# A change to a kernel

A Trainium2 kernel in Tile. Each change is traced through the code before it is run; then its result is given, and at the end why.

## The inputs

The reference program's inputs, by name, type and shape:

~~~text
L0_attn_u: float32 [2, 1024, 1024]
L0_attn_Lambda_ri: float32 [64, 2]
L0_attn_p_ri: float32 [64, 2]
L0_attn_q_ri: float32 [64, 2]
L0_attn_Vc_ri: float32 [64, 64, 2]
L0_attn_Ct_ri: float32 [1, 64, 2]
L0_attn_Bp: float32 [64, 1]
L0_attn_D: float32 [1]
L0_attn_log_step: float32 [1]
L0_ffn_gate_qweight: int32 [128, 2752]
L0_ffn_gate_scales: float32 [8, 2752]
L0_ffn_gate_qzeros: int32 [8, 344]
L0_ffn_gate_g_idx: int32 [1024]
L0_ffn_up_qweight: int32 [128, 2752]
L0_ffn_up_scales: float32 [8, 2752]
L0_ffn_up_qzeros: int32 [8, 344]
L0_ffn_up_g_idx: int32 [1024]
L0_ffn_down_qweight: int32 [344, 1024]
L0_ffn_down_scales: float32 [21, 1024]
L0_ffn_down_qzeros: int32 [21, 128]
L0_ffn_down_g_idx: int32 [2752]
~~~

## The kernel

This version passes the check below. Parts that the changes do not touch are left out, as marked.

~~~python
import math
from contextlib import ExitStack
import concourse.bass as bass
import concourse.tile as tile
from concourse import mybir
from concourse.masks import make_identity
from concourse._compat import with_exitstack
F32 = mybir.dt.float32
BF16 = mybir.dt.bfloat16
I32 = mybir.dt.int32
U8 = mybir.dt.uint8
F32R = mybir.dt.float32r
AF = mybir.ActivationFunctionType
ALU = mybir.AluOpType
AX = mybir.AxisListType
PSUM = bass.MemoryType.PSUM
DRAM = bass.MemoryType.DRAM
P = 128
HID = 1024
INTER = 2752
TOK = 2048
TB = 512
NT = TB // P
NC = HID // P
NF = (INTER + P - 1) // P
GK = 8
GD = 21
TW = 6
WIDE = INTER // P
HALF = INTER - WIDE * P
WAVES = [list(range(3 * w, 3 * w + 3)) for w in range(5)] + [[15, 16], [17, 18], [19, 20]]
STEPS = [(w, g) for w in range(len(WAVES)) for g in range(GK)]
NH = HID // 512
NST = 64
EPS = 1e-5
# ... lines 36 to 38 left out
ROUND = 12582912.0
def width(f):
    return min(P, INTER - f * P)
@with_exitstack
def macaron_s4_kernel(
# ... lines 44 to 57 left out
    gate_idx,
    up_qw,
    up_s,
    up_qz,
    up_idx,
    down_qw,
    down_s,
    down_qz,
    down_idx,
    c_rows,
    c_half,
    c_dft,
    c_eight,
    c_shift,
    c_row,
    out,
):
    nc = tc.nc
    u = u.flatten_outer_dims()
    out = out.flatten_outer_dims()
    const = ctx.enter_context(tc.tile_pool(name="const", bufs=1))
    small = ctx.enter_context(tc.tile_pool(name="small", bufs=2))
    xpool = ctx.enter_context(tc.tile_pool(name="x", bufs=10))
    xtpool = ctx.enter_context(tc.tile_pool(name="xT", bufs=2))
    hpool = ctx.enter_context(tc.tile_pool(name="h", bufs=2 * NF))
    wpool = ctx.enter_context(tc.tile_pool(name="w", bufs=6))
    gpool = ctx.enter_context(tc.tile_pool(name="g", bufs=2))
    ypool = ctx.enter_context(tc.tile_pool(name="y", bufs=4))
    apool = ctx.enter_context(tc.tile_pool(name="acc", bufs=6, space=PSUM))
    ppool = ctx.enter_context(tc.tile_pool(name="ps", bufs=2, space=PSUM))
    dpool = ctx.enter_context(tc.tile_pool(name="dram", bufs=1, space=DRAM))
    def bank(name):
        return ppool.tile([P, 512], F32, tag="ps", name=name)
    def acc(name):
        return apool.tile([P, 512], F32, tag="acc", name=name)
    def t4(name):
        return xpool.tile([P, HID], F32, tag="x", name=name)
    def t2(name, dt=F32):
        return hpool.tile([P, 512], dt, tag="h", name=name)
    ident = const.tile([P, P], F32, tag="ident", name="ident")
    make_identity(nc, ident)
    row_t = const.tile([P, 1], F32, tag="row", name="row_t")
    shift_t = const.tile([P, 1], I32, tag="shift", name="shift_t")
    x = {}
    ln = {}
    def load_x(b, src):
        x[b] = []
        for t in range(NT):
            xt = t4(f"x_{b}_{t}")
            nc.sync.dma_start(xt, src[t])
            x[b].append(xt)
    def rows_of(dram, b):
        return [dram[bass.ds(b * TB + t * P, P), :] for t in range(NT)]
    def moments(b, k, then=None):
        name = f"{b}_{k}"
        stats = small.tile([P, NT, 2, 6], F32, tag="stats", name=f"stats_{name}")
        mv = small.tile([P, NT, 2], F32, tag="mv", name=f"mv_{name}")
        for t in range(NT):
            for i in range(2):
                nc.vector.bn_stats(stats[:, t, i, :], x[b][t][:, bass.ts(i, 512)])
            nc.vector.bn_aggr(mv[:, t, :], stats[:, t, :, :].rearrange("p a s -> p (a s)"))
            if then:
                then(t, mv[:, t, 0:1])
        ve = small.tile([P, NT], F32, tag="ve", name=f"ve_{name}")
        nc.vector.tensor_scalar(ve, mv[:, :, 1], EPS, None, ALU.add)
        r = small.tile([P, NT], F32, tag="r", name=f"r_{name}")
        half = small.tile([P, NT], I32, tag="half", name=f"half_{name}")
        nc.vector.tensor_scalar(half, ve.bitcast(I32), 1, None, ALU.logical_shift_right)
        nc.vector.tensor_scalar(
            r.bitcast(I32), half, -1.0, float(0x5F3759DF), ALU.mult, ALU.add
        )
        ln[b] = (mv, ve, r)
    def deviations(b, k, sign=1.0):
        mv, ve, r = ln.pop(b)
        e = small.tile([P, NT], F32, tag="e", name=f"e_{b}_{k}")
        for three in (3.0, 12.0, 768.0):
            nc.vector.tensor_tensor(e, r, r, ALU.mult)
            nc.vector.tensor_tensor(e, e, ve, ALU.mult)
            nc.vector.scalar_tensor_tensor(r, e, three, r, ALU.subtract, ALU.mult)
        nc.vector.tensor_scalar(r, r, -sign / 8192, None, ALU.mult)
        for t in range(NT):
            ln[b, t] = (mv[:, t, 0:1], r[:, t : t + 1], k)
    def normalized(b, t):
        m, r, k = ln[b, t]
        n = t4(f"xn_{b}_{k}_{t}")
        nc.vector.tensor_scalar(n, x[b][t], m, r, ALU.subtract, ALU.mult)
        return n
    def turned(n, half, name, bank=bank):
        ps = bank(name)
        for k in range(4):
            nc.tensor.transpose(ps[:, bass.ts(k, P)], n[:, bass.ts(4 * half + k, P)], ident)
        return ps.rearrange("p (c t) -> p c t", c=4)
    pieces = {}
    def turn(b, t, n, half, bank=bank):
        k = ln[b, t][2]
        if b not in pieces:
            pieces[b] = [
                xtpool.tile([P, NC, TB], F32R, tag="xT", name=f"xT{w}_{b}_{k}") for w in ("h", "l")
            ]
        hi, lo = (a[:, 4 * half : 4 * half + 4, bass.ts(t, P)] for a in pieces[b])
        ps = turned(n, half, f"pt_{b}_{k}_{t}_{half}", bank)
        nc.scalar.copy(hi, ps)
        nc.vector.tensor_tensor(lo, ps, hi.bitcast(F32), ALU.subtract)
    def warm():
        ps = bank("warm")
        for _ in range(32):
            nc.tensor.transpose(ps[:, :P], ident, ident)
    UNITS = 2 * WIDE + 1
    rat = const.tile([P, UNITS, GK], F32, tag="rat", name="rat")
    ratd = const.tile([P, NC, GD], F32, tag="ratd", name="ratd")
    s_gu = const.tile([P, UNITS, GK], F32, tag="s_gu", name="s_gu")
    s_dn = const.tile([P, NC, GD], F32, tag="s_dn", name="s_dn")
    z_dram = dpool.tile([2 * GK, INTER], BF16, tag="z", name="z_dram")
    zd_dram = dpool.tile([GD, HID], BF16, tag="zd", name="zd_dram")
    ok = const.tile([P, 8], F32, tag="ok", name="ok")
    flag = const.tile([1, 1], I32, tag="flag", name="flag")
    SEG = 8
    SEGD = 4
    def zero_points():
        n, nd = INTER // 8 // SEG, HID // 8 // SEGD
        z = t2("zq").bitcast(I32)[:, : n + nd]
        nc.gpsimd.memset(z, 0)
        for i, src in enumerate((gate_qz, up_qz)):
            own = slice(GK * SEG * i, GK * SEG * (i + 1))
            nc.scalar.dma_start(z[own, :n], src.rearrange("g (s n) -> (g s) n", s=SEG))
        nc.scalar.dma_start(z[: GD * SEGD, n:], down_qz.rearrange("g (s n) -> (g s) n", s=SEGD))
        zi = t4("zi").bitcast(I32)[:, : 8 * (n + nd)]
        for k in range(8):
            nc.vector.tensor_scalar(
                zi.rearrange("p (a k) -> p k a", k=8)[:, k, :],
                z,
                4 * k,
                15,
                ALU.logical_shift_right,
                ALU.bitwise_and,
            )
        tab = t2("ztab").bitcast(BF16)[:, : 8 * (n + nd)]
        nc.vector.tensor_scalar(tab, zi, 1.0, None, ALU.add)
        nc.scalar.dma_start(z_dram.rearrange("g (s n) -> (g s) n", s=SEG), tab[:, : 8 * n])
        nc.scalar.dma_start(
            zd_dram.rearrange("g (s n) -> (g s) n", s=SEGD), tab[: GD * SEGD, 8 * n :]
        )
    def inverse(inv, s, name):
        sq = t2(f"sq_{name}")[:, : s.shape[1]]
        nc.vector.tensor_tensor(sq, s, s, ALU.mult)
        nc.vector.scalar_tensor_tensor(inv, sq, 2.0**-60, s, ALU.is_lt, ALU.add)
        nc.vector.reciprocal(inv, inv)
    def scales(k0, k1, queue=nc.sync):
        n = k1 - k0
        row = t4(f"srow_{k0}")
        for m, src in enumerate((gate_s, up_s)):
            queue.dma_start(row[m * GK : (m + 1) * GK, : n * P], src[:, k0 * P : k1 * P])
        ps = bank(f"ps_s{k0}")
        u0, u1 = 2 * k0, 2 * k1
        for k in range(n):
            nc.tensor.transpose(
                ps[:, bass.ts(k, 2 * GK)], row[: 2 * GK, bass.ts(k, P)], ident[: 2 * GK, : 2 * GK]
            )
        if k1 == WIDE:
            row = t2("srow_half")
            for m, src in enumerate((gate_s, up_s)):
                queue.dma_start(row[:GK, m * HALF : (m + 1) * HALF], src[:, WIDE * P :])
            nc.tensor.transpose(ps[:, bass.ts(2 * n, GK)], row[:GK, :P], ident[:GK, :GK])
            u1 = UNITS
        s = s_gu[:, u0:u1]
        flat = lambda a: a.rearrange("p u g -> p (u g)")
        nc.vector.tensor_copy(flat(s), ps[:, : (u1 - u0) * GK])
        inv = t2(f"inv_{k0}")[:, : (u1 - u0) * GK]
        inverse(inv, flat(s), k0)
        own = rat[:, u0:u1]
        inv = inv.rearrange("p (u g) -> p u g", g=GK)
        nc.vector.tensor_tensor(own[:, :, : GK - 1], s[:, :, : GK - 1], inv[:, :, 1:], ALU.mult)
        nc.vector.tensor_copy(own[:, :, GK - 1 :], s[:, :, GK - 1 :])
    def scales_down():
        ps = bank("ps_d")
        for i in range(2):
            row = t2(f"drow_{i}")
            nc.sync.dma_start(row[:GD], down_s[:, bass.ts(i, 512)])
            for k in range(4):
                nc.tensor.transpose(
                    ps[:, bass.ts(4 * i + k, GD)], row[:GD, bass.ts(k, P)], ident[:GD, :GD]
                )
        n = NC * GD
        flat = s_dn.rearrange("p c g -> p (c g)")
        nc.vector.tensor_copy(flat, ps[:, :n])
        inv = t2("inv_d")[:, :n]
        inverse(inv, flat, "d")
        inv = inv.rearrange("p (c g) -> p c g", c=NC)
# ... lines 246 to 249 left out
    def in_range(s, col):
        n = s.shape[1]
        sq = t2(f"rs_{col}")[:, :n]
        nc.vector.tensor_tensor(sq, s, s, ALU.mult)
        for k, (op, lim) in enumerate(((ALU.is_ge, 2.0**-60), (ALU.is_le, 2.0**60))):
            t = t2(f"rg_{col}_{k}")[:, :n]
            nc.vector.tensor_scalar(t, sq, lim, None, op)
            nc.vector.tensor_reduce(ok[:, col + k : col + k + 1], t, AX.X, ALU.min)
    def in_order():
        nc.gpsimd.memset(ok, 1.0)
        in_range(s_gu.rearrange("p u g -> p (u g)"), 0)
        in_range(s_dn.rearrange("p c g -> p (c g)"), 2)
        ix = t4("ix")
        for dst, src, o in ((row_t, c_row, HID - 2), (shift_t.bitcast(F32), c_shift.bitcast(F32), HID - 1)):
            nc.sync.dma_start(ix[:, o : o + 1], src)
# ... lines 265 to 271 left out
        nc.sync.dma_start(raw[full : full + 1, 2, : INTER - full * P], down_idx[full * P :].unsqueeze(0))
        f = t4("ixf")[:32, : 3 * P].rearrange("p (i k) -> p i k", i=3)
        nc.vector.tensor_copy(f, raw)
        nc.vector.tensor_scalar(f, f, float(GD - 1), None, ALU.min)
        want = small.tile([32, 1], F32, tag="want", name="want")
# ... lines 277 to 282 left out
        all_ok = small.tile([P, 1], F32, tag="all_ok", name="all_ok")
        nc.vector.tensor_reduce(all_ok, ok[:, 0:6], AX.X, ALU.min)
        ps = bank("ps_ok")
        nc.tensor.matmul(ps[:1, :1], all_ok, ok[:, 6:7], start=True, stop=True)
        nc.vector.tensor_scalar(flag, ps[:1, :1], P - 0.5, None, ALU.is_lt)
    def units(w):
        got = [2 * f + i for i in range(2) for f in WAVES[w]]
        return got + [2 * WIDE] * (w == len(WAVES) - 1)
    width_of = lambda w: len(units(w)) * P
    w_q = [
        dpool.tile([HID, width_of(w)], F32, tag=f"wq{w}", name=f"wq{w}") for w in range(len(WAVES))
    ]
    wd_q = [dpool.tile([INTER, 512], F32, tag=f"wdq{a}", name=f"wdq{a}") for a in range(NH)]
    def columns(w):
        f0, f1 = WAVES[w][0], WAVES[w][-1] + 1
        got = [(i, f0 * P, f1 * P) for i in range(2)]
        if w == len(WAVES) - 1:
            got += [(i, WIDE * P, INTER) for i in range(2)]
        o = 0
        for i, lo, hi in got:
            yield slice(o, o + hi - lo), i, lo, hi
            o += hi - lo
    packed = {}
    NIBBLES = 0x0F0F0F0F
    def fetch(w):
        raw = t4(f"raw_{w}").bitcast(I32)[:, : width_of(w)]
        for own, i, lo, hi in columns(w):
            nc.sync.dma_start(raw[:, own], (gate_qw, up_qw)[i][:, lo:hi])
        packed[w] = [raw, None]
    def fetch_zeros(w):
        z = t4(f"z_{w}").bitcast(BF16)[:, : width_of(w)]
        for own, i, lo, hi in columns(w):
            src = z_dram[GK * i : GK * i + GK, lo:hi]
            nc.sync.dma_start(z[:, own], src.unsqueeze(1).to_broadcast([GK, 16, hi - lo]))
        packed[w][1] = z
    def bytes_of(raw, even):
        nc.vector.tensor_scalar(even, raw, NIBBLES, None, ALU.bitwise_and)
        nc.vector.tensor_scalar(raw, raw, 4, NIBBLES, ALU.logical_shift_right, ALU.bitwise_and)
        view = lambda a: a.bitcast(U8).rearrange("p (n k) -> p k n", k=4)
        return view(even), view(raw)
    def split(w):
        raw = packed[w][0]
        even = t4(f"even_{w}").bitcast(I32)[:, : width_of(w)]
        packed[w][0] = bytes_of(raw, even)
    def dequantize(w, j):
        parts, z = packed[w]
        q = wpool.tile([P, width_of(w)], F32R, tag="w", name=f"q_{w}_{j}")
        src = parts[j % 2][:, j // 2, :]
        nc.vector.tensor_tensor(q, src, z, ALU.subtract)
        dst = w_q[w].rearrange("(r j) n -> j r n", j=8)[j]
        nc.sync.dma_start(dst, q.bitcast(F32))
        if j == 7:
            packed.pop(w)
    def fetch_down(a, rt):
        n = min(P, INTER // 8 - rt * P)
        cs = bass.ts(a, 512)
        both = t4(f"rawd_{a}_{rt}").bitcast(I32)[:n].rearrange("p (i n) -> p i n", i=2)
        nc.sync.dma_start(both[:, 0], down_qw[rt * P : rt * P + n, cs])
        z = t4(f"zd_{a}_{rt}").bitcast(BF16)[:n, :512]
        g0 = 8 * rt
        full = min(8, GD - g0)
        src = zd_dram[g0 : g0 + full, cs]
        nc.sync.dma_start(z[: 16 * full], src.unsqueeze(1).to_broadcast([full, 16, 512]))
        if n > 16 * full:
            rest = n - 16 * full
            nc.sync.dma_start(z[16 * full :], zd_dram[GD - 1 : GD, cs].to_broadcast([rest, 512]))
        packed[a, rt] = (both, z)
    def split_down(a, rt):
        both, z = packed[a, rt]
        packed[a, rt] = (bytes_of(both[:, 0], both[:, 1]), z)
    def dequantize_down(a, rt, j):
        parts, z = packed[a, rt]
        n = z.shape[0]
        q = wpool.tile([P, 512], F32R, tag="w", name=f"qd_{a}_{rt}_{j}")[:n]
        nc.vector.tensor_tensor(q, parts[j % 2][:, j // 2, :], z, ALU.subtract)
        rows = wd_q[a][8 * P * rt : 8 * P * rt + 8 * n]
        nc.sync.dma_start(rows.rearrange("(r j) n -> j r n", j=8)[j], q.bitcast(F32))
        if j == 7:
            packed.pop((a, rt))
    def first_weights(up, dn, at):
        for w in range(1, len(WAVES)):
            s0 = 8 * w - 12
            at(up, max(0, s0 - 3), lambda w=w: (fetch(w), fetch_zeros(w)))
            at(up, max(0, s0 - 1), lambda w=w: split(w))
            for j in range(8):
                s = s0 + j if w > 1 else j // 2
                at(up, s, lambda w=w, j=j: dequantize(w, j))
        s0 = len(STEPS) - 12
        when = lambda n: (up, s0 + n) if n < 12 else (dn, (5 * (n - 12)) // 6)
        for n in range(6 * 8):
            k, j = divmod(n, 8)
            a, rt = divmod(k, 3)
            if j == 0:
                at(*when(max(0, n - 3)), lambda a=a, rt=rt: fetch_down(a, rt))
                at(*when(max(0, n - 1)), lambda a=a, rt=rt: split_down(a, rt))
            at(*when(n), lambda a=a, rt=rt, j=j: dequantize_down(a, rt, j))
    AHEAD = 3
    def load_w(j, s):
        w, g = STEPS[s]
        t = wpool.tile([P, width_of(w)], F32R, tag="w", name=f"w_{j}_{s}")
        nc.sync.dma_start(t.bitcast(F32), w_q[w][bass.ts(g, P), :])
        return t
    def load_down(j, a, f):
        t = wpool.tile([P, 512], F32R, tag="w", name=f"wd_{j}_{a}_{f}")
        m = width(f)
        for o in range(0, P, m):
            nc.sync.dma_start(t[o : o + m].bitcast(F32), wd_q[a][f * P : f * P + m, :])
        return t
    h = {}
    def scaled(on_act, dst, src, sc):
        if on_act:
            nc.scalar.activation(dst, src, AF.Copy, scale=sc)
        else:
            nc.vector.tensor_tensor(dst, src, sc.to_broadcast([P, TB]), ALU.mult)
    def gate_up(j, b, hooks):
        hi, lo = pieces.pop(b)
        ps = {}
        ready = {s: load_w(j, s) for s in range(AHEAD)}
        for s, (wi, g) in enumerate(STEPS):
            if s + AHEAD < len(STEPS):
                ready[s + AHEAD] = load_w(j, s + AHEAD)
            for hook in hooks.get(s, ()):
                hook()
            w = ready.pop(s)
            fs = WAVES[wi]
            n = len(fs)
            order = [(2 * f + i, i * n + u) for u, f in enumerate(fs) for i in range(2)]
            if wi == len(WAVES) - 1:
                order.append((2 * WIDE, 2 * n))
            for pos, (unit, col) in enumerate(order):
                if g == 0:
                    ps[unit] = acc(f"pg_{j}_{unit}")
                p = ps[unit]
                for k, part in enumerate((lo, hi)):
                    nc.tensor.matmul(
                        p,
                        w[:, bass.ts(col, P)],
                        part[:, g, :],
                        start=(g == 0 and k == 0),
                        stop=(g == GK - 1 and k == 1),
                        skip_group_check=True,
                    )
                if g < GK - 1:
                    on_act = unit % 2 == 0 or (j == 0 and pos == 1)
                    if unit == 2 * WIDE:
                        on_act = g % 2 == 0
                    scaled(on_act, p, p, rat[:, unit, g : g + 1])
                elif unit == 2 * WIDE:
                    gated_half(j, ps.pop(unit))
                elif unit % 2:
                    gated(j, unit // 2, ps.pop(unit - 1), ps.pop(unit))
    def gated(j, f, pg, pu):
        g = gpool.tile([P, TB], F32, tag="g", name=f"g_{j}_{f}")
        nc.scalar.activation(g, pg, AF.Silu, scale=rat[:, 2 * f, GK - 1 :])
        hf = gpool.tile([P, TB], F32, tag="hf", name=f"hf_{j}_{f}")
        last = rat[:, 2 * f + 1, GK - 1 :]
        nc.vector.scalar_tensor_tensor(hf, pu, last, g, ALU.mult, ALU.mult)
        hi = hpool.tile([P, TB], F32R, tag="h", name=f"hh_{j}_{f}")
        nc.gpsimd.tensor_copy(hi, hf)
        lo = hpool.tile([P, TB], F32R, tag="h", name=f"hl_{j}_{f}")
        nc.gpsimd.tensor_tensor(lo, hf, hi.bitcast(F32), ALU.subtract)
        h[f] = (hi, lo)
    def gated_half(j, p):
        last = rat[:, 2 * WIDE, GK - 1 :]
        low, high = slice(0, HALF), slice(HALF, P)
        g = gpool.tile([P, TB], F32, tag="g", name=f"g_{j}_half")
        nc.scalar.activation(g[high], p[low], AF.Silu, scale=last[low])
        hf = gpool.tile([P, TB], F32, tag="hf", name=f"hf_{j}_half")
        nc.vector.scalar_tensor_tensor(hf[high], p[high], last[high], g[high], ALU.mult, ALU.mult)
        both = hpool.tile([P, TB], F32R, tag="h", name=f"hb_{j}")
        nc.vector.tensor_copy(both[high], hf[high])
        nc.vector.tensor_tensor(both[low], hf[high], both[high].bitcast(F32), ALU.subtract)
        h[WIDE] = (both,)
    yT = {}
    def down(j, b, hooks):
        steps = [(a, f) for a in range(NH) for f in range(NF)]
        ready = {d: load_down(j, *steps[d]) for d in range(AHEAD)}
        for d, (a, f) in enumerate(steps):
            if d + AHEAD < len(steps):
                ready[d + AHEAD] = load_down(j, *steps[d + AHEAD])
            for hook in hooks.get(d, ()):
                hook()
            w = ready.pop(d)
            if f == 0:
                ps = [acc(f"po_{j}_{a}_{c}") for c in range(4)]
            for c in range(4):
                for k, part in enumerate(reversed(h[f])):
                    nc.tensor.matmul(
                        ps[c],
                        w[:, bass.ts(c, P)],
                        part,
                        start=(f == 0 and k == 0),
                        stop=(f == NF - 1),
                        skip_group_check=True,
                    )
                on_act = c % 2 == 0 or (j == 0 and c == 1 and f % 4 < 3)
                if f < GD - 1:
                    scaled(on_act, ps[c], ps[c], ratd[:, 4 * a + c, f : f + 1])
                elif f == NF - 1:
                    y = ypool.tile([P, TB], F32, tag="y", name=f"y_{j}_{a}_{c}")
                    scaled(on_act, y, ps[c], ratd[:, 4 * a + c, GD - 1 :])
                    yT[a, c] = y
        h.clear()
    def back(b, a, t):
        ps = bank(f"pb_{b}_{a}_{t}")
        for c in range(4):
            nc.tensor.transpose(ps[:, bass.ts(c, P)], yT[a, c][:, bass.ts(t, P)], ident)
        part = x[b][t][:, bass.ts(a, 512)]
        nc.vector.tensor_tensor(part, part, ps, ALU.add)
    toeplitz = const.tile([P, HID], F32, tag="toeplitz", name="toeplitz")
    k_dram = dpool.tile([1, P - 1 + HID], F32, tag="k", name="k_dram")
    s4 = {}
    def s4_poles():
        vc = t4("s4_vc").rearrange("p (c m) -> p c m", c=8)
        free = vc[:, 4:8, :].rearrange("p c m -> p (c m)")
        used = [0]
        def tiny(n=1, dt=F32):
            used[0] += n
            return free[:, used[0] - n : used[0]].bitcast(dt)
        vec = tiny(8).rearrange("p (v c) -> p v c", c=2)
        vcr = vc[:, 0:2, :].rearrange("p c m -> p (c m)")[:, : 2 * NST]
# ... lines 504 to 510 left out
        nc.sync.dma_start(ls, log_step.partition_broadcast(P))
        rows = [t4("s4_sin"), t4("s4_cos")]
        for i in range(2):
            nc.sync.dma_start(rows[i], c_rows[i].partition_broadcast(P))
# ... lines 515 to 533 left out
        nc.vector.tensor_scalar(neg, vec[:, 0, :], -1.0, None, ALU.mult)
        dr = t4("s4_dr")
        nc.scalar.activation(dr, cs, AF.Copy, scale=neg[:, 0:1])
        di = sn
        nc.scalar.activation(di, sn, AF.Copy, scale=alpha)
        yield
        nc.vector.scalar_tensor_tensor(di, cs, neg[:, 1:2], di, ALU.mult, ALU.add)
# ... lines 541 to 543 left out
        yield
        sq = t4("s4_sq")
        nc.vector.tensor_tensor(sq, di, di, ALU.mult)
        yield
# ... lines 548 to 584 left out
    def s4_roots():
        ps = bank("s4_sums")
        for c in range(NC):
            nc.tensor.matmul(
                ps[:, 8 * c : 8 * c + 8],
                s4["poles"][:, bass.ts(c, P)],
# ... lines 591 to 593 left out
            )
        work = t4("s4_work")
        used = [0]
        def tiny(n):
            used[0] += n
            return work[:, used[0] - n : used[0]]
        sums = tiny(8 * NC).rearrange("p (c k) -> p c k", k=8)
        nc.vector.tensor_copy(sums.rearrange("p c k -> p (c k)"), ps[:, : 8 * NC])
# ... lines 602 to 610 left out
        def op(o, l, r, f):
            if o not in tmp:
                tmp[o] = tiny(NC)
            nc.vector.tensor_tensor(tmp[o], l, r, f)
            return tmp[o]
        mul, add, sub = ALU.mult, ALU.add, ALU.subtract
        yield
# ... lines 618 to 645 left out
    def s4_response():
        tables = [t4("s4_tc"), t4("s4_ts")]
        for i in range(2):
            nc.sync.dma_start(tables[i], c_dft[:, i, :])
        ps = bank("s4_k")
        for r in range(8):
            for i in range(2):
                nc.tensor.matmul(
                    ps[:, r : r + 1],
                    tables[i].rearrange("p (a r) -> p r a", r=8)[:, r, :],
# ... lines 656 to 658 left out
                )
        k = t4("s4_response")
        d, none = k[:1, 8:9], k[:1, P : 2 * P - 1]
        nc.sync.dma_start(d, dskip.unsqueeze(0))
# ... lines 663 to 668 left out
    def s4_toeplitz():
        both = [t4("s4_rows"), t4("s4_turn")]
        rows, turn = both[0], both[1][:, :P]
        nc.gpsimd.memset(turn, 0.0)
        nc.gpsimd.affine_select(
            out=turn,
            in_=turn,
            pattern=[[1, P]],
# ... lines 677 to 681 left out
        first = k_dram[:]
# ... lines 683 to 691 left out
    def s4_tables():
        yield from s4_poles()
        yield
        yield from s4_roots()
        yield
        s4_response()
        yield
        s4_toeplitz()
# ... lines 700 to 715 left out
    def turn_whole(n, name):
        s = t4(name).rearrange("p (c t) -> p c t", c=NC)
        for half in range(2):
            ps = turned(n, half, f"{name}_{half}")
            dst = s[:, 4 * half : 4 * half + 4, :]
            if half:
                nc.vector.tensor_copy(dst, ps)
            else:
                nc.scalar.copy(dst, ps)
        return s
    def general():
        w_f = [
            dpool.tile([P, 2, NC, width(f)], F32, tag=f"wf{f}", name=f"wf{f}") for f in range(NF)
        ]
        wd_f = [dpool.tile([width(f), HID], F32, tag=f"wdf{f}", name=f"wdf{f}") for f in range(NF)]
        def one_hot(dst, idx_dram, n, groups, packed, name):
            raw = t4(f"ix_{name}")
            i = raw[:, :n].bitcast(I32)
            nc.sync.dma_start(i, idx_dram.partition_broadcast(P))
            f = t4(f"if_{name}")[:, :n]
            nc.vector.tensor_copy(f, i)
            neg = raw[:, :n]
# ... lines 738 to 744 left out
        def gather_table(dst, s_dram, z_dram, groups, n, name):
            s = t4(f"s_{name}")[:, :n]
            nc.gpsimd.memset(s, 0.0)
            for k in range(3):
                nc.sync.dma_start(s[32 * k : 32 * k + groups, :], s_dram)
            z = small.tile([P, P], I32, tag="z", name=f"z_{name}")[96:P, : n // 8]
# ... lines 751 to 759 left out
            for k in range(1, 3):
                for lo in range(k, 3):
                    rows = slice(32 * lo, 32 * lo + 32)
                    nc.vector.tensor_tensor(s[rows, :], s[rows, :], dst[rows, :], ALU.subtract)
                    nc.vector.tensor_copy(dst[rows, :], s[rows, :])
        def table(s_dram, z_dram, groups, n, name):
            tab = t2(f"tab_{name}").bitcast(BF16)
            gather_table(tab[:, :n], s_dram, z_dram, groups, n, name)
            return tab
        def weights(part, lhsT_of, rhs_of, n, parts, name):
            view = lambda ps: ps[: part.shape[0], : n * parts]
            for what, rows, op in (("z", slice(96, P), ALU.subtract), ("s", slice(0, 96), ALU.mult)):
                ps = bank(f"p{what}_{name}")
                for k in range(parts):
                    lhsT = lhsT_of(k)[rows]
                    nc.tensor.matmul(
                        ps[: lhsT.shape[1], k * n : (k + 1) * n],
                        lhsT,
# ... lines 778 to 780 left out
                    )
                src = part.bitcast(I32) if what == "z" else part
                nc.vector.tensor_tensor(part, src, view(ps), op)
        oh = []
        for i, ix in enumerate((gate_idx, up_idx)):
            o = t2(f"oh_{i}").bitcast(BF16)
            one_hot(o, ix, HID, GK, True, f"{i}")
            oh.append(o)
        for f in range(NF):
# ... lines 790 to 798 left out
            for i, src in enumerate((gate_qw, up_qw)):
                qw = t2(f"qw_{f}_{i}").bitcast(I32)[:, :m]
                nc.sync.dma_start(qw, src[:, f * P : f * P + m])
                for a in range(2):
                    w = t2(f"w1_{f}_{i}_{a}")[:, : 4 * m]
                    for j in range(4):
                        nc.vector.tensor_scalar(
# ... lines 806 to 825 left out
        for c0 in range(0, INTER, HID):
            n = min(HID, INTER - c0)
            o = t2(f"ohd_{c0}").bitcast(BF16)
            one_hot(o[:, :n], down_idx[c0 : c0 + n], n, GD, False, f"d{c0}")
            ohd.append(o)
        for f in range(NF):
            m = width(f)
            wd = t4(f"wd1_{f}")
            wi = wd.bitcast(I32)[:m]
            for k in range(8):
# ... lines 836 to 849 left out
        def packed_rows(n, t, xt, name):
            for half in range(2):
                ps = bank(f"{name}_{t}_{half}")
                for k in range(4):
                    src = n.rearrange("p (r j) -> p j r", j=NC)[:, 4 * half + k, :]
                    nc.tensor.transpose(ps[:, bass.ts(k, P)], src, ident)
                for k in range(4):
                    nc.vector.tensor_copy(xt[4 * half + k][:, bass.ts(t, P)], ps[:, bass.ts(k, P)])
        def feed_forward(b, k):
            moments(b, k)
            deviations(b, k)
            xt = [t2(f"xt_{b}_{k}_{c}") for c in range(NC)]
            for t in range(NT):
                packed_rows(normalized(b, t), t, xt, f"pp_{b}_{k}")
            hs = []
            for f in range(NF):
                m = width(f)
                got = []
                for i in range(2):
                    ps = acc(f"pf_{b}_{k}_{f}_{i}")
                    for a in range(2):
                        w = t2(f"wl_{b}_{k}_{f}_{i}_{a}").rearrange("p (j n) -> p j n", j=4)
                        w = w[:, :, :m]
                        nc.sync.dma_start(w, w_f[f][:, i, 4 * a : 4 * a + 4, :])
                        for j in range(4):
                            c = 4 * a + j
                            nc.tensor.matmul(
                                ps[:m], w[:, j, :], xt[c], start=(c == 0), stop=(c == NC - 1)
                            )
                    got.append(ps)
                g = gpool.tile([P, TB], F32, tag="g", name=f"gf_{b}_{k}_{f}")
                nc.scalar.activation(g[:m], got[0][:m], AF.Silu)
                hf = t2(f"hf_{b}_{k}_{f}")
                nc.vector.tensor_tensor(hf[:m], g[:m], got[1][:m], ALU.mult)
                hs.append(hf)
            for t0 in range(0, NT, 2):
                ps = {(t, nh): acc(f"pd_{b}_{k}_{t}_{nh}") for t in (t0, t0 + 1) for nh in range(2)}
                for f in range(NF):
                    m = width(f)
                    wd = t4(f"wdl_{b}_{k}_{t0}_{f}")
                    nc.sync.dma_start(wd[:m], wd_f[f])
                    for (t, nh), p in ps.items():
                        nc.tensor.matmul(
                            p,
                            hs[f][:m, bass.ts(t, P)],
# ... lines 895 to 901 left out
        for _ in s4_tables():
            pass
        for b in range(TOK // TB):
# ... lines 905 to 907 left out
            deviations(b, 2)
            for t in range(NT):
                s = turn_whole(normalized(b, t), f"gt_{b}_{t}")
                convolve(b, t, lambda c: s[:, c, :], f"g{b}_{t}")
            feed_forward(b, 3)
            for t, dst in enumerate(rows_of(out, b)):
                nc.sync.dma_start(dst, x[b][t])
            x.pop(b)
    x_dram = [dpool.tile([P, HID], F32, tag=f"xs{t}", name=f"xs{t}") for t in range(TOK // P)]
    saved = lambda b: x_dram[b * NT : (b + 1) * NT]
    JOBS = [(0, 1), (1, 1), (0, 3), (1, 3), (2, 1), (3, 1), (2, 3), (3, 3)]
    def fast():
        for j, (b, k) in enumerate(JOBS):
            prev = JOBS[j - 1] if j else None
            after = JOBS[j + 1] if j + 1 < len(JOBS) else None
            up, dn = {}, {}
            def at(hooks, s, f):
                hooks.setdefault(s, []).append(f)
            if prev:
                pb, pk = prev
                for t in range(NT):
                    at(up, t, lambda t=t: back(pb, 1, t))
                if pk == 1:
                    late = 30 if j == 1 else 0
                    at(up, 4, lambda: moments(pb, 2))
                    at(up, 5, lambda: deviations(pb, 2))
                    s4x, s4n = {}, {}
                    def norm(t):
                        s4n[t] = normalized(pb, t)
                    def swap(t):
                        s4x[t] = turn_whole(s4n.pop(t), f"st_{pb}_{t}")
                    def conv(t):
                        s = s4x.pop(t)
                        convolve(pb, t, lambda c: s[:, c, :], f"{pb}_{t}")
                    for t in range(NT):
                        at(up, late + 8 + 4 * t, lambda t=t: norm(t))
                        at(up, late + 10 + 4 * t, lambda t=t: swap(t))
                        at(up, late + 12 + 4 * t, lambda t=t: conv(t))
                    at(up, late + 27, lambda: moments(pb, 3))
                    at(up, late + 28, lambda: deviations(pb, 3))
                    def save():
                        for t, dst in enumerate(saved(pb)):
                            nc.sync.dma_start(dst, x[pb][t])
                    at(up, late + 28, save)
                else:
                    def store():
                        for t, dst in enumerate(rows_of(out, pb)):
                            nc.sync.dma_start(dst, x[pb][t])
                        x.pop(pb)
                    at(up, 4, store)
            if j == 0:
                for s, k0, k1 in ((2, 3, 11), (12, 11, 19), (20, 19, WIDE)):
                    at(up, s, lambda k0=k0, k1=k1: scales(k0, k1))
                at(up, 28, scales_down)
                first_weights(up, dn, at)
            if j == 1:
                tables = s4_tables()
                for s in range(2, 42):
                    at(up, s, lambda: next(tables, None))
            if j == 2:
                at(up, 30, in_order)
            if after:
                ab, ak = after
                if ak == 1:
                    at(up, 55 if j == 0 else 6, lambda: load_x(ab, rows_of(u, ab)))
                    stage, o = (dn, 0) if j == 0 else (up, 44)
                    at(stage, o, lambda: moments(ab, 1))
                    at(stage, o + 1, lambda: deviations(ab, 1))
                an = {}
                def anorm(t):
                    an[t] = normalized(ab, t)
                o = 3 if j == 0 else 0
                for t in range(NT):
                    at(dn, o + 1 + 4 * t, lambda t=t: anorm(t))
                    at(dn, o + 2 + 4 * t, lambda t=t: turn(ab, t, an[t], 0))
                    at(dn, o + 4 + 4 * t, lambda t=t: turn(ab, t, an[t], 1))
            at(dn, 21, lambda: load_x(b, rows_of(u, b) if k == 1 else saved(b)))
            for t in range(NT):
                at(dn, NF + 5 + 4 * t, lambda t=t: back(b, 0, t))
            gate_up(j, b, up)
            down(j, b, dn)
        b = JOBS[-1][0]
        for t, dst in enumerate(rows_of(out, b)):
            back(b, 1, t)
            nc.sync.dma_start(dst, x[b][t])
    zero_points()
    x[0] = [t4(f"x_0_{t}") for t in range(NT)]
    for t, src in enumerate(rows_of(u, 0)):
        nc.sync.dma_start(x[0][t], src)
        if t == 1:
            fetch(0)
    warm()
    scales(0, 3, nc.scalar)
    split(0)
    fetch_zeros(0)
    first = []
    def less_mean(t, m):
        n = t4(f"xn_0_1_{t}")
        nc.scalar.activation(n, x[0][t], AF.Identity, bias=m, scale=-1.0)
        first.append(n)
    moments(0, 1, less_mean)
    deviations(0, 1, -1.0)
    for i in range(8):
        dequantize(0, i)
    for t in range(NT):
        nc.scalar.activation(first[t], first[t], AF.Copy, scale=ln[0, t][1])
        turn(0, t, first[t], 0, acc)
    for t in range(NT):
        turn(0, t, first[t], 1)
    x.pop(0)
    fast()
    x.clear()
    other = nc.values_load(flag)
    with tc.If(other > 0):
        general()
_INS = [
    "L0_attn_u",
    "L0_attn_Lambda_ri",
    "L0_attn_p_ri",
    "L0_attn_q_ri",
    "L0_attn_Vc_ri",
    "L0_attn_Ct_ri",
    "L0_attn_Bp",
    "L0_attn_D",
    "L0_attn_log_step",
    "L0_ffn_gate_qweight",
    "L0_ffn_gate_scales",
    "L0_ffn_gate_qzeros",
    "L0_ffn_gate_g_idx",
    "L0_ffn_up_qweight",
# ... lines 1038 to 1045 left out
_OUTS = [((2, 1024, 1024), "float32")]
def _constants():
    import numpy as _np
    L = HID
# ... lines 1050 to 1052 left out
    half = _np.stack([_np.cos(a), _np.sin(a)]).reshape(2, NC, P).transpose(2, 0, 1)
    turn = 2 * _np.pi * ((_np.arange(P)[:, None] * k[None, :]) % L) / L
    dft = _np.stack([_np.cos(turn), _np.sin(turn)], axis=1)
    e = _np.arange(8)
    r = (e[:, None, None] - e[None, :, None]) * e[None, None, :]
# ... lines 1058 to 1060 left out
    f = lambda v: _np.ascontiguousarray(v, dtype=_np.float32)
    return {
        "c_rows": f(rows),
        "c_half": f(half),
# ... lines 1065 to 1069 left out
def kernel(**inputs):
    import numpy as _np
    import concourse.bacc as _bacc
    import concourse.tile as _tile
    from concourse import mybir as _mybir
    from concourse.bass_utils import run_bass_kernel_spmd as _run
    nc = _bacc.Bacc("TRN2", target_bir_lowering=False, num_devices=1)
# ... lines 1077 to 1079 left out
    for name, a in given.items():
        arrays[f"in_{name}_dram"] = a
        args.append(
            nc.dram_tensor(
# ... lines 1084 to 1086 left out
    for i, (shape, dtype) in enumerate(_OUTS):
        dt = _mybir.dt.from_np(_np.dtype(dtype))
        args.append(nc.dram_tensor(f"out_{i}_dram", shape, dt, kind="ExternalOutput").ap())
# ... lines 1090 to 1092 left out
    got = tuple(r.results[0][f"out_{i}_dram"] for i in range(len(_OUTS)))
    return got[0]
~~~

## The check

Each version is built for the chip and then run in the instruction-level simulator with its race detector on. The run must end, and the outputs must be finite and agree with the reference within bounds. A version can fail by a data race, a semaphore race, a deadlock, NaN or inf, wrong values, a read of memory that it has not written, or a refusal by the build. The simulator fills memory that was never written with NaN and refuses most reads of bytes that still belong to an earlier tile. Tile gives a tile its slot at its first write; tiles of one tag take their slots in the order in which the code first writes them, while other ready work may be reordered; a deadlock over slots is found when the kernel is built.

## Change 1, to the kernel above

~~~diff
--- before.py
+++ after.py
@@ -73,6 +73,20 @@
     out,
 ):
     nc = tc.nc
+    def in_written_order(*engines):
+        last = {}
+        for ins in list(nc.cur_bb.bb.instructions):
+            if ins.engine in engines:
+                if ins.engine in last:
+                    tc.add_manual_dep(
+                        ins,
+                        last[ins.engine],
+                        mybir.DependencyInfo(
+                            mybir.DependencyClass.NoSync, mybir.DependencyReason.DATA
+                        ),
+                        reason="written order",
+                    )
+                last[ins.engine] = ins.name
     u = u.flatten_outer_dims()
     out = out.flatten_outer_dims()
     const = ctx.enter_context(tc.tile_pool(name="const", bufs=1))
@@ -158,10 +172,6 @@
         ps = turned(n, half, f"pt_{b}_{k}_{t}_{half}", bank)
         nc.scalar.copy(hi, ps)
         nc.vector.tensor_tensor(lo, ps, hi.bitcast(F32), ALU.subtract)
-    def warm():
-        ps = bank("warm")
-        for _ in range(32):
-            nc.tensor.transpose(ps[:, :P], ident, ident)
     UNITS = 2 * WIDE + 1
     rat = const.tile([P, UNITS, GK], F32, tag="rat", name="rat")
     ratd = const.tile([P, NC, GD], F32, tag="ratd", name="ratd")
@@ -302,6 +312,7 @@
         for i, lo, hi in got:
             yield slice(o, o + hi - lo), i, lo, hi
             o += hi - lo
+    first_tile = wpool.tile([P, width_of(0)], F32R, tag="w", name="w_0_0")
     packed = {}
     NIBBLES = 0x0F0F0F0F
     def fetch(w):
@@ -331,6 +342,8 @@
         nc.vector.tensor_tensor(q, src, z, ALU.subtract)
         dst = w_q[w].rearrange("(r j) n -> j r n", j=8)[j]
         nc.sync.dma_start(dst, q.bitcast(F32))
+        if w == 0:
+            nc.sync.dma_start(first_tile[j:P:8].bitcast(F32), q[: P // 8].bitcast(F32))
         if j == 7:
             packed.pop(w)
     def fetch_down(a, rt):
@@ -365,7 +378,7 @@
             at(up, max(0, s0 - 3), lambda w=w: (fetch(w), fetch_zeros(w)))
             at(up, max(0, s0 - 1), lambda w=w: split(w))
             for j in range(8):
-                s = s0 + j if w > 1 else j // 2
+                s = s0 + j if w > 1 else (1, 2, 3, 3, 4, 4, 5, 5)[j]
                 at(up, s, lambda w=w, j=j: dequantize(w, j))
         s0 = len(STEPS) - 12
         when = lambda n: (up, s0 + n) if n < 12 else (dn, (5 * (n - 12)) // 6)
@@ -378,6 +391,8 @@
             at(*when(n), lambda a=a, rt=rt, j=j: dequantize_down(a, rt, j))
     AHEAD = 3
     def load_w(j, s):
+        if j == s == 0:
+            return first_tile
         w, g = STEPS[s]
         t = wpool.tile([P, width_of(w)], F32R, tag="w", name=f"w_{j}_{s}")
         nc.sync.dma_start(t.bitcast(F32), w_q[w][bass.ts(g, P), :])
@@ -423,7 +438,7 @@
                         skip_group_check=True,
                     )
                 if g < GK - 1:
-                    on_act = unit % 2 == 0 or (j == 0 and pos == 1)
+                    on_act = unit % 2 == 0 or (j == 0 and pos == 1 and g % 4 < 3)
                     if unit == 2 * WIDE:
                         on_act = g % 2 == 0
                     scaled(on_act, p, p, rat[:, unit, g : g + 1])
@@ -959,6 +974,8 @@
                 for s, k0, k1 in ((2, 3, 11), (12, 11, 19), (20, 19, WIDE)):
                     at(up, s, lambda k0=k0, k1=k1: scales(k0, k1))
                 at(up, 28, scales_down)
+                for t in range(NT):
+                    at(up, t, lambda t=t: turn(0, t, first[t], 1))
                 first_weights(up, dn, at)
             if j == 1:
                 tables = s4_tables()
@@ -996,26 +1013,29 @@
         nc.sync.dma_start(x[0][t], src)
         if t == 1:
             fetch(0)
-    warm()
-    scales(0, 3, nc.scalar)
-    split(0)
     fetch_zeros(0)
     first = []
     def less_mean(t, m):
         n = t4(f"xn_0_1_{t}")
         nc.scalar.activation(n, x[0][t], AF.Identity, bias=m, scale=-1.0)
         first.append(n)
+        if t == 1:
+            split(0)
+        if t == 2:
+            scales(0, 3, nc.scalar)
     moments(0, 1, less_mean)
     deviations(0, 1, -1.0)
     for i in range(8):
         dequantize(0, i)
-    for t in range(NT):
-        nc.scalar.activation(first[t], first[t], AF.Copy, scale=ln[0, t][1])
-        turn(0, t, first[t], 0, acc)
-    for t in range(NT):
-        turn(0, t, first[t], 1)
+    for t in range(NT + 1):
+        if t < NT:
+            nc.scalar.activation(first[t], first[t], AF.Copy, scale=ln[0, t][1])
+        if t:
+            turn(0, t - 1, first[t - 1], 0, acc)
+    in_written_order(mybir.EngineType.Activation)
     x.pop(0)
     fast()
+    in_written_order(mybir.EngineType.DVE)
     x.clear()
     other = nc.values_load(flag)
     with tc.If(other > 0):
~~~

### Trace

1. Hunks in order.
   - `in_written_order`: NoSync edges between successive instructions of an engine.
   - `warm` removed: one "ps" bank and its transposes of `ident` go.
   - `first_tile`: tag "w", `[128, 768]` F32R, 6 slots.
   - `dequantize`: for w == 0, a second DMA, `first_tile[j:P:8]` from `q[:16]`.
   - `first_weights`: wave 1 at steps (1, 2, 3, 3, 4, 4, 5, 5) instead of j // 2.
   - `load_w`: returns `first_tile` for j == s == 0.
   - `on_act`: pos 1 of job 0 goes to VectorE when g % 4 == 3.
   - `fast`, j == 0: `turn(0, t, first[t], 1)` becomes a hook at `up` steps 0 to 3.
   - Prelude: `split(0)` and `scales(0, 3, ...)` move into `less_mean`; half 0 turns are staggered with the scaling; the half 1 loop is removed; the two ordering calls are added.

2. Ordering helper. Each instruction gets an edge to the previous one of its engine. The first call covers ScalarE work of the prelude only, since it stands before `fast()`; the second covers the VectorE work written before it, `fast()` included. The edges follow the written program, so they are harmless if every VectorE instruction can run before the next written one. That depends on slots and is taken up in step 8.

3. Removal of `warm`. Its bank was read by nobody. It initialised nothing that is used later, and `ident` still reaches the transposes through tracked dependencies. Closed.

4. Contents of `first_tile`. Does it equal `w_q[0][0:128]`? The DRAM row for q row r is 8r + j. For j = 0 the slice is partitions 0, 8, ..., 120, and for j = 7 it is 7, 15, ..., 127; both have 16 entries, matching `q[:16]`. The width is 3 * 2 * 128 = 768 on both sides. The eight DMAs cover all 128 partitions. The stride of 8 is in dim 0, which the Trainium skill's DMA page names as the dim that supplies the partition. Contents agree.

5. Slots of tag "w". First writes run `q_0_0`, `first_tile`, `q_0_1` to `q_0_4`, which is six. `q_0_5` needs a slot; `q_0_0` is read only by its two DMAs, so its slot returns. `first_tile` stays live to step 0, leaving five for the q tiles, each freed by DMAs alone. Slots come from a free pool, so `q_0_6` need not take `first_tile`'s. At step 0 the live loads are `first_tile`, w1, w2, w3. No hold-up here.

6. Wave 1 timing. Is w_q[1] complete before its first load? `gate_up` at step s first runs `ready[s + AHEAD] = load_w(j, s + AHEAD)` and then the hooks. At s = 5 it loads step 8, and STEPS[8] = (1, 0), so it reads `w_q[1][0:128]`. The new table puts j = 6 and j = 7 in the hooks of step 5, written after that load. Rows 6, 7, 14, 15, ... are unwritten when the load is traced; the later DMA becomes a write after the read. Previously j = 7 stood at step 3. So the load would fetch DRAM rows that nothing wrote: a read of unwritten memory when the program runs. Wave 2 has s0 = 4, ends at step 11, and its first load is at s = 13, which is fine.

7. Prelude moves, tag "x", 10 slots. `even_0` comes after `less_mean(1)`, `srow_0` after `less_mean(2)`. With x0 to x2 finished by then, the live set at `srow_0` is x3, raw, z, even, xn0, xn1, xn2, srow: 8, then xn3 makes 9. `packed[0][1]` is set by `fetch_zeros(0)` before `split(0)`, which replaces only element 0. `rat` and `s_gu` for k0 = 0 are written before `gate_up`. The staggered loop scales `first[t]`, then turns t - 1, through t = 4, so all four half 0 turns occur. Closed.

8. Delayed half 1 turns. Which tile do they write? `turn` holds:
   `if b not in pieces: pieces[b] = [xtpool.tile(...) ...]`.
   In the prelude, `turn(0, 0, ..., 0, acc)` makes pair A, and the half 0 turns write chunks 0 to 3 of it. Then `gate_up(0, 0, up)` begins with `hi, lo = pieces.pop(b)`, before its step loop. The hook of step 0 calls `turn(0, 0, first[0], 1)`: 0 is no longer in `pieces`, so a second pair B is created. `ln[0, t]` still exists, so the call proceeds. Steps 1 to 3 write further into B.

9. Consequence for values. `gate_up` holds A. At g = 4 its matmuls read `part[:, 4, :]`, in chunks 4 to 7, which are never written in A now that the old half 1 loop is gone.

10. Consequence for slots. `xtpool` has bufs=2 and both slots of tag "xT" hold A's hi and lo. B's first writes, `nc.scalar.copy(hi, ps)` and the VectorE subtract into `lo`, need those slots. A is released only after its last reader, the step 63 matmuls of job 0. Can other work pass around this?
   - The step 0 and step 1 turns take the two "ps" banks; each is read by the blocked copy, so neither returns.
   - The step 2 turn needs a third bank, and `scales(3, 11)` at step 2 calls `bank("ps_s3")`, later in the same tag order.
   - `scales(3, 11)` writes `rat` units 6 to 21, needed by `scaled` at wave 1.
   - So wave 1 waits for a "ps" bank, the bank waits for B, B for A's release, and the release for step 63.
   The cycle exists even without written order.
   - With the VectorE chain it is tighter: the subtract into B's `lo` is written before step 0's odd-unit `scaled`, which must follow it.

11. `on_act`, pos 1, g = 3 and 7: g = 7 is the gated branch, so only g = 3 moves. VectorE multiplies the PSUM tile in place by a broadcast `rat` column, the form already used for odd units at pos 3. It has one PSUM tensor input and 4-byte output. Legal.

12. Weighing. Left-out parts (`down`, `convolve`, `s4_*` and others) do not bear on these lines. Three faults stand: unwritten rows of w_q[1], unwritten chunks of pair A, and the slot cycle. The first two need a run. The cycle is certain on every schedule and is met while the kernel is scheduled, before any data moves. The forecast is a deadlock over the "xT" slots, found at build.

Verdict before the run: it deadlocks (chance of passing: 2 in 100).

### Result

The version deadlocked.

~~~text
DeadlockException: Deadlock detected!
Tile xTh_0_1_292 (needed by I-299, InstTensorCopy from kernel.py::173) is waiting for a slot of tag 'xT' of pool 'xT' (bufs=2); all of that tag's slots are held by xTh_0_1_254, xTl_0_1_255.
If the tiles on a line above must be live at the same time, raise bufs= for their tag or give some of them another tag.
  line 1110, in kernel: with _tile.TileContext(nc) as tc:
~~~

## Trying a fix

Steps 8 and 10 found it: `xTh_0_1_292`, needed by I-299 at line 173, is pair B's hi; `xTh_0_1_254` and `xTl_0_1_255`, pair A, hold both slots. The pop must follow the hooks. Step 6's late `w_q[1]` writes need mending too, by the hooks of step 4.

~~~diff
--- before.py
+++ after.py
@@ -379,5 +379,5 @@
             at(up, max(0, s0 - 1), lambda w=w: split(w))
             for j in range(8):
-                s = s0 + j if w > 1 else (1, 2, 3, 3, 4, 4, 5, 5)[j]
+                s = s0 + j if w > 1 else (1, 2, 3, 3, 4, 4, 4, 4)[j]
                 at(up, s, lambda w=w, j=j: dequantize(w, j))
         s0 = len(STEPS) - 12
@@ -411,5 +411,5 @@
             nc.vector.tensor_tensor(dst, src, sc.to_broadcast([P, TB]), ALU.mult)
     def gate_up(j, b, hooks):
-        hi, lo = pieces.pop(b)
+        hi, lo = pieces[b]
         ps = {}
         ready = {s: load_w(j, s) for s in range(AHEAD)}
@@ -447,4 +447,5 @@
                 elif unit % 2:
                     gated(j, unit // 2, ps.pop(unit - 1), ps.pop(unit))
+        pieces.pop(b)
     def gated(j, f, pg, pu):
         g = gpool.tile([P, TB], F32, tag="g", name=f"g_{j}_{f}")
~~~

The four delayed turns now find pair A and fill chunks 4 to 7 before step 4 reads them; no other turn runs inside `gate_up`, so the later pop hides nothing. All eight parts of `w_q[1]` precede the load at step 5. Step 4 has four "w" loads live, leaving two slots that DMAs free for its four q tiles. The VectorE chain through left-out code remains the main risk; a pass is likely. Chance of passing: 85 in 100.

The patched version passed the check.

The run confirms that the patched version builds and passes the check; it was not run on a chip. The patch cures the fault: the delayed turns fill the pair that `gate_up` reads. It adds no ordering and gives up one part of the change, the last two wave 1 parts at step 5, now hooked at step 4. The pop and the table were tested together, so the run proves neither alone.

## Why change 1 failed

The deciding rule is that a tile's slot returns after the tile's last access, here its last reader. A second tile of a full tag therefore cannot be written first if, for every tile that holds one of the tag's slots, that last access itself waits for the write. The VectorE chain makes the wait direct: `in_written_order` puts the new `lo` subtract before the `scaled` calls that the job needs to go on.

Before the change every half 1 turn for job 0 stood ahead of `fast()`, and those for each later job stand in the hooks of the `down` before it, so the early pop did no harm.

On a chip. The build stops while the instructions are being ordered, so no program exists and nothing reaches a chip.

The trace in hindsight. Step 8 decided it and step 10 closed the cycle. The message shows pair B's hi waiting for the two slots that pair A holds; it does not print the rest of the cycle, which follows from the code.

Step 2 is false where it says that the slots behind the VectorE chain are taken up in step 8: step 10 takes them up.

Step 10 is false where it places `bank("ps_s3")` "later in the same tag order" than the step 2 turn. `fast` adds the `scales` hooks before the `turn` hooks, so at step 2 `ps_s3` is the third bank and the turn's is the fourth. The blockage of wave 1 stands.

Step 6's fault follows from the code, but no run showed it: the build stopped first, and the patched version's table ends at step 4. The unwritten chunks of step 9 were not run either, and the patched version does not have them.

Step 12 is false where it counts `down` among the left-out parts: `down` is printed in full. The trace's verdict rested on no left-out lines; the forecast for the patch did depend on them, for the VectorE chain.

To carry over. When work that fills a cached tile is moved from before a function into its hooks, check whether the function has already popped the cache entry. If it has, the fill goes to a second tile and misses the one that the function reads, even where a slot is free. Then count the slots of that tag for the second tile and find when the first is released.
